# A change to a kernel

A Trainium2 kernel in raw Bass. Each change is traced through the code before it is run; then its result is given, and at the end why.

## The kernel

This version passes the check below.

~~~python
from contextlib import ExitStack
import concourse.bass as bass
from concourse import mybir
F32 = mybir.dt.float32
F32R = mybir.dt.float32r
I32 = mybir.dt.int32
ALU = mybir.AluOpType
ACT = mybir.ActivationFunctionType
P = 128
QUAD = 32
QUADS = P // QUAD
LOOKED_UP = [4, 6, 7, 8, 11, 12, 15, 20, 21]
ROWS_K = 125
def runs(features):
    out = []
    for n, f in enumerate(features):
        if out and out[-1][1] + out[-1][2] == f:
            out[-1][2] += 1
        else:
            out.append([n, f, 1])
    return out
def build_tower(nc, ids, ids_by_feature, dense_ctx_t, tables, W1, b1, W2, b2, W3, out):
    batch, FEATS = ids.shape
    D = tables[0].shape[1]
    TILES = batch // P
    CTX = dense_ctx_t.shape[0]
    H1, H2 = W2.shape
    H1C, H2C = H1 // P, H2 // P
    SLOTS = (FEATS - 1 + 1) // QUADS + 1
    MOVED_SLOTS = 3
    K_SLOTS = SLOTS - MOVED_SLOTS
    SHORT = QUADS * MOVED_SLOTS - 2
    GAP = QUAD - SHORT
    assert QUADS * 2 * MOVED_SLOTS - 2 <= GAP
    FIRST_SLOT = [1, 1, 0, 0]
    CTX_ROWS = CTX // 2
    assert CTX_ROWS <= SHORT
    gathered_features = [f for f in range(FEATS) if f not in LOOKED_UP]
    FGROUPS = [gathered_features[n:n + 4] for n in range(0, len(gathered_features), 4)]
    NFG = len(FGROUPS)
    NK = len(LOOKED_UP)
    CH = tables[LOOKED_UP[0]].shape[0] // ROWS_K
    SPRAY = 120
    RING = 3
    DVE_CH = CH - 1
    SG = QUADS
    UNITG = 8
    UNITS = P // (SG * UNITG)
    WIDTH = SG * (FEATS - 1)
    ROWS = QUAD * (SG - 1) + FEATS
    with ExitStack() as ctx:
        def sb(name, shape, dt=F32):
            return ctx.enter_context(nc.sbuf_tensor(name, shape, dt))
        def pb(name, shape):
            return ctx.enter_context(nc.psum_tensor(name, shape, F32))
        def sem(name):
            return ctx.enter_context(nc.semaphore(name))
        ids_sb = sb("ids_sb", [P, TILES, FEATS], I32)
        emb = sb("emb", [P, TILES, sum(map(len, FGROUPS)), D])
        embT = sb("embT", [P, TILES, P, QUAD])
        table = sb("table", [P, RING, CH, D])
        idrow = sb("idrow", [P, RING, batch], I32)
        idrel = sb("idrel", [P, 2, batch])
        hi = sb("hi", [P, 2, CH, D], F32R)
        lo = sb("lo", [P, 2, CH, D], F32R)
        onehot = sb("onehot", [P, 2, CH, batch], F32R)
        base_i = sb("base_i", [P, 1], I32)
        base_f = sb("base_f", [P, 1])
        pairs = sb("pairs", [P, 2, SLOTS, P])
        w1_sb = sb("w1_sb", [P, K_SLOTS, H1])
        w2_sb = sb("w2_sb", [P, H1C, H2])
        w3_sb = sb("w3_sb", [P, H2C])
        b1_sb = sb("b1_sb", [P, H1C])
        b2_sb = sb("b2_sb", [P, H2C])
        h1T = sb("h1T", [P, H1C, P])
        h2T = sb("h2T", [P, H2C, P])
        y_sb = sb("y_sb", [P, TILES])
        ident = sb("ident", [P, P])
        warm = sb("warm", [P, 1])
        chunk = sb("chunk", [P, 1])
        near = sb("near", [P, batch])
        tr_ps = pb("tr_ps", [P, 2, 4, P])
        gram_ps = pb("gram_ps", [P, 2, UNITG, P])
        acc = pb("acc", [P, 2, 4 * P])
        ids_loaded = sem("ids_loaded")
        table_loaded = [sem(f"table_loaded{r}") for r in range(RING)]
        gathered = [sem(f"gathered{g}") for g in range(NFG)]
        w1_zeroed = sem("w1_zeroed")
        pads_zeroed = sem("pads_zeroed")
        ident_zero = sem("ident_zero")
        ident_ready = sem("ident_ready")
        base_i_ready = sem("base_i_ready")
        base_f_ready = sem("base_f_ready")
        idrel_ready = sem("idrel_ready")
        near_ready = sem("near_ready")
        chunk_ready = sem("chunk_ready")
        weights_loaded = sem("weights_loaded")
        w1_loaded = sem("w1_loaded")
        onehot_by_dve = sem("onehot_by_dve")
        onehot_by_act = sem("onehot_by_act")
        hi_ready = sem("hi_ready")
        lo_ready = sem("lo_ready")
        looked_up = sem("looked_up")
        vectors_out = sem("vectors_out")
        transposed = sem("transposed")
        embT_by = [sem("embT_by_dve"), sem("embT_by_act")]
        gram_done = sem("gram_done")
        pairs_by_dve = sem("pairs_by_dve")
        pairs_by_act = sem("pairs_by_act")
        rows_moved = [sem("rows_moved0"), sem("rows_moved1")]
        pairs_zeroed = sem("pairs_zeroed")
        ctx_loaded = sem("ctx_loaded")
        h1_done = sem("h1_done")
        relu1_by_act = sem("relu1_by_act")
        relu1_by_dve = sem("relu1_by_dve")
        h2_done = sem("h2_done")
        relu2_by_act = sem("relu2_by_act")
        relu2_by_dve = sem("relu2_by_dve")
        y_done = sem("y_done")
        y_copied = sem("y_copied")
        stored = sem("stored")
        def tr(t, groups):
            return [("transposes", t, g) for g in groups] if t < TILES else []
        STEPS = tr(1, range(NK - 1 - NFG, NFG - 1)) + [("gram", 0, 0), ("gram", 0, 1)]
        STEPS += tr(1, [NFG - 1]) + [("gram", 0, 2), ("gram", 0, 3)]
        for t in range(1, TILES - 1):
            STEPS += [("gram", t, 0), ("gram", t, 1)] + tr(t + 1, [0]) + [("gram", t, 2), ("h1", t - 1, None)]
            STEPS += tr(t + 1, [1]) + [("h2", t - 1, None), ("gram", t, 3)] + tr(t + 1, [2]) + [("y", t - 1, None)]
            STEPS += tr(t + 1, range(3, NFG))
        t = TILES - 1
        STEPS += [("gram", t, u) for u in range(UNITS)]
        STEPS += [("h1", t - 1, None), ("h2", t - 1, None), ("h1", t, None), ("y", t - 1, None),
                  ("h2", t, None), ("y", t, None)]
        MOVES = QUADS
        IN_LOOKUPS = [(0, g) for g in range(NFG)] + [(1, g) for g in range(NK - 1 - NFG)]
        def tr_index(t, g):
            return t * NFG + g
        def h2_ps(t, m):
            return acc[:, m, 2 * P:3 * P] if t < TILES - 2 else gram_ps[:, 0, 4 * m, :]
        def y_ps(t):
            return acc[:, 1, 3 * P + t:3 * P + t + 1] if t < TILES - 2 else gram_ps[:, 1, 0, t:t + 1]
        block = ctx.enter_context(nc.Block())
        @block.sync
        def _(sp):
            def load_table(k):
                f, r = LOOKED_UP[k], k % RING
                if k >= RING:
                    sp.wait_ge(lo_ready, k - RING + 1)
                src = tables[f].rearrange("(k c) d -> k c d", c=CH)
                sp.dma_start(idrow[0:ROWS_K, r, :],
                             ids_by_feature[f].partition_broadcast(ROWS_K)).then_inc(table_loaded[r], 16)
                sp.dma_start(table[0:SPRAY, r, :, :], src[0:SPRAY, :, :]).then_inc(table_loaded[r], 16)
                sp.dma_start(table[SPRAY:ROWS_K, r, :, :], src[SPRAY:, :, :]).then_inc(table_loaded[r], 16)
            sp.dma_start(ids_sb[:, :, :], ids.rearrange("(p t) f -> p t f", t=TILES)).then_inc(ids_loaded, 16)
            for k in range(RING):
                load_table(k)
            def load_context(t):
                for q in range(2):
                    sp.dma_start(pairs[QUAD * q:QUAD * q + CTX_ROWS, t % 2, 0, :],
                                 dense_ctx_t[CTX_ROWS * q:CTX_ROWS * (q + 1), t, :]).then_inc(ctx_loaded, 16)
            sp.dma_start(b1_sb[:, :], b1).then_inc(weights_loaded, 16)
            sp.dma_start(b2_sb[:, :], b2).then_inc(weights_loaded, 16)
            sp.dma_start(w3_sb[:, :], W3).then_inc(weights_loaded, 16)
            for k in range(RING, NK):
                load_table(k)
            sp.wait_ge(w1_zeroed, 1)
            row = 0
            for j in range(1, FEATS):
                a, q = divmod(j + 1, QUADS)
                at = QUAD * q + (GAP if a < MOVED_SLOTS else 0)
                sp.dma_start(w1_sb[at:at + j, a if a < MOVED_SLOTS else a - MOVED_SLOTS, :],
                             W1[row:row + j, :]).then_inc(w1_loaded, 16)
                row += j
            for q in range(2):
                sp.dma_start(w1_sb[QUAD * q + GAP:QUAD * q + GAP + CTX_ROWS, 0, :],
                             W1[row:row + CTX_ROWS, :]).then_inc(w1_loaded, 16)
                row += CTX_ROWS
            sp.dma_start(w2_sb[:, :, :], W2.rearrange("(c k) n -> k c n", k=P)).then_inc(weights_loaded, 16)
            sp.wait_ge(pairs_zeroed, 1)
            load_context(0)
            load_context(1)
            for t in range(TILES):
                sp.wait_ge(pairs_by_dve, UNITS * (t + 1))
                sp.wait_ge(pairs_by_act, UNITS * (t + 1))
                sp.wait_ge(ctx_loaded, 16 * 2 * min(t + 2, TILES))
                for q in range(QUADS):
                    sp.dma_start(pairs[QUAD * q + GAP:QUAD * (q + 1), t % 2, MOVED_SLOTS:2 * MOVED_SLOTS, :],
                                 pairs[QUAD * q:QUAD * q + SHORT, t % 2, 0:MOVED_SLOTS, :]).then_inc(rows_moved[t % 2], 16)
                if t + 2 < TILES:
                    sp.wait_ge(rows_moved[t % 2], 16 * MOVES * (t // 2 + 1))
                    load_context(t + 2)
            sp.wait_ge(y_copied, 2)
            sp.dma_start(out.rearrange("(p t) o -> p (t o)", t=TILES), y_sb[:, :]).then_inc(stored, 16)
            sp.wait_ge(stored, 16)
        @block.gpsimd
        def _(pool):
            nc.gpsimd.iota(base_i[:, :], pattern=[[0, 1]], base=0, channel_multiplier=-CH).then_inc(base_i_ready, 1)
            nc.gpsimd.memset(ident[:, :], 0.0).then_inc(ident_zero, 1)
            pool.wait_ge(ident_zero, 1)
            nc.gpsimd.affine_select(out=ident[:, :], in_=ident[:, :], compare_op=ALU.not_equal, fill=1.0,
                                    base=0, pattern=[[-1, P]], channel_multiplier=1).then_inc(ident_ready, 1)
            nc.gpsimd.memset(w1_sb[:, :, :], 0.0).then_inc(w1_zeroed, 1)
            pool.wait_ge(ids_loaded, 16)
            for t in range(TILES):
                n = 0
                for g, group in enumerate(FGROUPS):
                    if t > 0:
                        pool.wait_ge(gathered[g], 16 * len(group) * t)
                    for f in group:
                        pool.indirect_dma_start(emb[:, t, n, :], None, tables[f],
                                                bass.IndirectOffsetOnAxis(ids_sb[:, t, f:f + 1], 0),
                                                ).then_inc(gathered[g], 16)
                        n += 1
        @block.tensor
        def _(pe):
            def transposes(t, g):
                n = tr_index(t, g)
                pe.wait_ge(gathered[g], 16 * len(FGROUPS[g]) * (t + 1))
                if n >= 2:
                    pe.wait_ge(embT_by[n % 2], n // 2)
                first = sum(map(len, FGROUPS[:g]))
                for k in range(len(FGROUPS[g])):
                    last = nc.tensor.transpose(tr_ps[:, n % 2, k, :], emb[:, t, first + k, :], ident[:, :])
                last.then_inc(transposed, 1)
            def look_up(k):
                b = k % 2
                pe.wait_ge(hi_ready, k + 1)
                if k >= 2:
                    pe.wait_ge(vectors_out, k - 1)
                for c in range(CH):
                    if c < DVE_CH:
                        pe.wait_ge(onehot_by_dve, DVE_CH * k + c + 1)
                    else:
                        pe.wait_ge(onehot_by_act, k + 1)
                    nc.tensor.matmul(acc[:, b, :], hi[0:ROWS_K, b, c, :], onehot[0:ROWS_K, b, c, :],
                                     start=(c == 0), stop=False)
                pe.wait_ge(lo_ready, k + 1)
                for c in range(CH):
                    last = nc.tensor.matmul(acc[:, b, :], lo[0:ROWS_K, b, c, :], onehot[0:ROWS_K, b, c, :],
                                            start=False, stop=(c == CH - 1))
                last.then_inc(looked_up, 1)
            def gram(t, n):
                if n == 0:
                    groups = tr_index(t + 1, 0)
                    pe.wait_ge(embT_by[0], -(-groups // 2))
                    pe.wait_ge(embT_by[1], groups // 2)
                u = UNITS * t + n
                if u >= 2:
                    pe.wait_ge(pairs_by_dve, u - 1)
                    pe.wait_ge(pairs_by_act, u - 1)
                vectors = embT[:, t, :, :].rearrange("d p f -> d (p f)")
                for g in range(UNITG):
                    p0 = SG * (UNITG * n + g)
                    last = nc.tensor.matmul(gram_ps[0:ROWS, u % 2, g, 0:WIDTH], vectors[:, QUAD * p0:QUAD * p0 + ROWS],
                                            embT[:, t, p0:p0 + SG, 1:FEATS], start=True, stop=True)
                last.then_inc(gram_done, 1)
            def h1(t):
                pe.wait_ge(pairs_by_dve, UNITS * (t + 1))
                pe.wait_ge(pairs_by_act, UNITS * (t + 1))
                pe.wait_ge(w1_loaded, 16 * (FEATS + 1))
                pe.wait_ge(rows_moved[t % 2], 16 * MOVES * (t // 2 + 1))
                for n in range(H1C):
                    for a in range(K_SLOTS):
                        last = nc.tensor.matmul(acc[:, n // 2, P * (n % 2):P * (n % 2 + 1)],
                                                w1_sb[:, a, P * n:P * (n + 1)], pairs[:, t % 2, a + MOVED_SLOTS, :],
                                                start=(a == 0), stop=(a == K_SLOTS - 1))
                    if n % 2 == 1:
                        last.then_inc(h1_done, 1)
            def h2(t):
                pe.wait_ge(weights_loaded, 16 * 4)
                pe.wait_ge(relu1_by_act, t + 1)
                pe.wait_ge(relu1_by_dve, t + 1)
                if t >= TILES - 2:
                    pe.wait_ge(pairs_by_dve, UNITS * TILES)
                    pe.wait_ge(pairs_by_act, UNITS * TILES)
                for m in range(H2C):
                    for c in range(H1C):
                        last = nc.tensor.matmul(h2_ps(t, m), w2_sb[:, c, P * m:P * (m + 1)], h1T[:, c, :],
                                                start=(c == 0), stop=(c == H1C - 1))
                    last.then_inc(h2_done, 1)
            def y(t):
                pe.wait_ge(relu2_by_act, t + 1)
                pe.wait_ge(relu2_by_dve, t + 1)
                for m in range(H2C):
                    last = nc.tensor.matmul(y_ps(t), h2T[:, m, :], w3_sb[:, m:m + 1],
                                            start=(m == 0), stop=(m == H2C - 1))
                last.then_inc(y_done, 1)
            pe.wait_ge(ident_ready, 1)
            for k in range(NK):
                if k >= 1:
                    transposes(*IN_LOOKUPS[k - 1])
                look_up(k)
            pe.wait_ge(vectors_out, NK)
            pe.wait_ge(pads_zeroed, 1)
            for kind, t, arg in STEPS:
                if kind == "transposes":
                    transposes(t, arg)
                elif kind == "gram":
                    gram(t, arg)
                elif kind == "h1":
                    h1(t)
                elif kind == "h2":
                    h2(t)
                else:
                    y(t)
        def move_pairs(copy, t, n, s):
            view = gram_ps[QUAD * s:QUAD * s + FEATS, (UNITS * t + n) % 2, :, :]
            p0 = SG * UNITG * n
            for q in range(QUADS):
                a = FIRST_SLOT[q]
                col = (FEATS - 1) * s + QUADS * a + q - 2
                src = view[:, :, col:col + QUADS * (SLOTS - 1 - a) + 1:QUADS]
                dst = pairs[QUAD * q:QUAD * q + FEATS, t % 2, a:SLOTS, p0 + s:p0 + SG * UNITG:SG]
                last = copy(dst.rearrange("r a g -> r g a"), src)
            return last
        def move_vectors(copy, t, g):
            for k, f, n in runs(FGROUPS[g]):
                last = copy(embT[:, t, :, f:f + n],
                            tr_ps[:, tr_index(t, g) % 2, k:k + n, :].rearrange("d f p -> d p f"))
            return last
        @block.vector
        def _(dve):
            def transposes(t, g):
                if tr_index(t, g) % 2 == 0:
                    dve.wait_ge(transposed, tr_index(t, g) + 1)
                    move_vectors(nc.vector.tensor_copy, t, g).then_inc(embT_by[0], 1)
            nc.vector.memset(chunk[:, :], -float(CH - 1)).then_inc(chunk_ready, 1)
            dve.wait_ge(base_i_ready, 1)
            nc.vector.tensor_copy(base_f[:, :], base_i[:, :]).then_inc(base_f_ready, 1)
            nc.vector.memset(pairs[:, :, 0, :], 0.0)
            nc.vector.memset(pairs[:, :, SLOTS - 1, :], 0.0).then_inc(pairs_zeroed, 1)
            nc.vector.memset(embT[:, :, :, FEATS:QUAD], 0.0).then_inc(pads_zeroed, 1)
            for k in range(NK):
                r, b = k % RING, k % 2
                dve.wait_ge(idrel_ready, k + 1)
                if k >= 2:
                    dve.wait_ge(looked_up, k - 1)
                for c in range(DVE_CH):
                    nc.vector.tensor_scalar(onehot[0:ROWS_K, b, c, :], idrel[0:ROWS_K, b, :], float(c), None,
                                            ALU.is_equal).then_inc(onehot_by_dve, 1)
                dve.wait_ge(hi_ready, k + 1)
                nc.vector.tensor_tensor(lo[0:ROWS_K, b, :, :], table[0:ROWS_K, r, :, :], hi[0:ROWS_K, b, :, :],
                                        ALU.subtract).then_inc(lo_ready, 1)
                if k >= 2:
                    transposes(*IN_LOOKUPS[k - 2])
            transposes(*IN_LOOKUPS[NK - 2])
            for kind, t, arg in STEPS:
                if kind == "transposes":
                    transposes(t, arg)
                elif kind == "gram":
                    if t >= 2 and arg == 0:
                        dve.wait_ge(h1_done, 2 * (t - 1))
                    dve.wait_ge(gram_done, UNITS * t + arg + 1)
                    for s in (0, 1):
                        last = move_pairs(nc.vector.tensor_copy, t, arg, s)
                    last.then_inc(pairs_by_dve, 1)
                elif kind == "h1":
                    dve.wait_ge(weights_loaded, 16 * 4)
                    dve.wait_ge(h1_done, 2 * t + 2)
                    for n in (2, 3):
                        last = nc.vector.tensor_scalar(h1T[:, n, :], acc[:, 1, P * (n % 2):P * (n % 2 + 1)],
                                                       b1_sb[:, n:n + 1], 0.0, ALU.add, ALU.max)
                    last.then_inc(relu1_by_dve, 1)
                elif kind == "h2":
                    dve.wait_ge(h2_done, 2 * t + 2)
                    nc.vector.tensor_scalar(h2T[:, 1, :], h2_ps(t, 1), b2_sb[:, 1:2], 0.0,
                                            ALU.add, ALU.max).then_inc(relu2_by_dve, 1)
            dve.wait_ge(y_done, TILES)
            n = TILES - 2
            nc.vector.tensor_copy(y_sb[:, n:TILES], gram_ps[:, 1, 0, n:TILES]).then_inc(y_copied, 1)
            nc.vector.tensor_copy(y_sb[:, 0:n], acc[:, 1, 3 * P:3 * P + n]).then_inc(y_copied, 1)
        @block.scalar
        def _(act):
            def transposes(t, g):
                if tr_index(t, g) % 2 == 1:
                    act.wait_ge(transposed, tr_index(t, g) + 1)
                    move_vectors(nc.scalar.copy, t, g).then_inc(embT_by[1], 1)
            def vectors(k):
                act.wait_ge(looked_up, k + 1)
                nc.scalar.copy(embT[:, :, :, LOOKED_UP[k]],
                               acc[:, k % 2, :].rearrange("d (t p) -> d t p", t=TILES)).then_inc(vectors_out, 1)
            act.wait_ge(chunk_ready, 1)
            nc.scalar.activation(warm[:, :], chunk[:, :], ACT.Square)
            act.wait_ge(base_f_ready, 1)
            for k in range(NK):
                r, b = k % RING, k % 2
                act.wait_ge(table_loaded[r], 16 * 3 * (k // RING + 1))
                if k >= 2:
                    act.wait_ge(looked_up, k - 1)
                nc.scalar.activation(idrel[0:ROWS_K, b, :], idrow[0:ROWS_K, r, :], ACT.Identity,
                                     bias=base_f[0:ROWS_K, :]).then_inc(idrel_ready, 1)
                nc.scalar.copy(hi[0:ROWS_K, b, :, :], table[0:ROWS_K, r, :, :]).then_inc(hi_ready, 1)
                act.wait_ge(idrel_ready, k + 1)
                nc.scalar.activation(near[0:ROWS_K, :], idrel[0:ROWS_K, b, :], ACT.Square,
                                     bias=chunk[0:ROWS_K, :]).then_inc(near_ready, 1)
                act.wait_ge(near_ready, k + 1)
                nc.scalar.activation(onehot[0:ROWS_K, b, CH - 1, :], near[0:ROWS_K, :], ACT.Relu,
                                     bias=1.0, scale=-1.0).then_inc(onehot_by_act, 1)
                if k >= 1:
                    vectors(k - 1)
                if k >= 2:
                    transposes(*IN_LOOKUPS[k - 2])
            transposes(*IN_LOOKUPS[NK - 2])
            vectors(NK - 1)
            for kind, t, arg in STEPS:
                if kind == "transposes":
                    transposes(t, arg)
                elif kind == "gram":
                    if t >= 2 and arg == 0:
                        act.wait_ge(h1_done, 2 * (t - 1))
                    act.wait_ge(gram_done, UNITS * t + arg + 1)
                    for s in (2, 3):
                        last = move_pairs(nc.scalar.copy, t, arg, s)
                    last.then_inc(pairs_by_act, 1)
                elif kind == "h1":
                    act.wait_ge(weights_loaded, 16 * 4)
                    act.wait_ge(h1_done, 2 * t + 1)
                    for n in (0, 1):
                        last = nc.scalar.activation(h1T[:, n, :], acc[:, 0, P * n:P * (n + 1)], ACT.Relu,
                                                    bias=b1_sb[:, n:n + 1])
                    last.then_inc(relu1_by_act, 1)
                elif kind == "h2":
                    act.wait_ge(h2_done, 2 * t + 1)
                    nc.scalar.activation(h2T[:, 0, :], h2_ps(t, 0), ACT.Relu,
                                         bias=b2_sb[:, 0:1]).then_inc(relu2_by_act, 1)
def kernel(**inputs):
    import numpy as np
    import concourse.bacc as bacc
    from concourse.bass_utils import run_bass_kernel_spmd
    ids, ctx = inputs["ids"], inputs["dense_ctx"]
    tiles = ids.shape[0] // P
    laid = {
        "ids": ids,
        "ids_by_feature": ids.reshape(P, tiles, -1).transpose(2, 1, 0).reshape(-1, ids.shape[0]),
        "ctx_t": ctx.reshape(P, tiles, -1).transpose(2, 1, 0),
        "W1": inputs["W_top1"],
        "b1": inputs["b_top1"].reshape(-1, P).T,
        "W2": inputs["W_top2"],
        "b2": inputs["b_top2"].reshape(-1, P).T,
        "W3": inputs["W_top3"].reshape(-1, P).T,
    }
    feats = ids.shape[1]
    for f in range(feats):
        laid[f"tbl_{f}"] = inputs[f"tbl_{f}"]
    nc = bacc.Bacc("TRN2", target_bir_lowering=False, num_devices=1)
    arrays, aps = {}, {}
    for name, a in laid.items():
        a = np.ascontiguousarray(a)
        arrays[f"in_{name}"] = a
        aps[name] = nc.dram_tensor(f"in_{name}", a.shape, mybir.dt.from_np(a.dtype), kind="ExternalInput").ap()
    out = nc.dram_tensor("out_y", (ids.shape[0], 1), F32, kind="ExternalOutput").ap()
    build_tower(nc, aps["ids"], aps["ids_by_feature"], aps["ctx_t"], [aps[f"tbl_{f}"] for f in range(feats)],
                aps["W1"], aps["b1"], aps["W2"], aps["b2"], aps["W3"], out)
    r = run_bass_kernel_spmd(nc, [arrays], core_ids=[0])
    return r.results[0]["out_y"]
~~~

## The check

Each version is built for the chip and then run in the instruction-level simulator with its race detector on. The run must end, and the outputs must be finite and agree with the reference within bounds. A version can fail by a data race, a semaphore race, a deadlock, NaN or inf, wrong values, a read of memory that it has not written, or a refusal by the build. The simulator fills memory that was never written with NaN and refuses most reads of bytes that still belong to an earlier tile.

## Change 1, to the kernel above

~~~diff
--- before.py
+++ after.py
@@ -42,12 +42,13 @@
     CH = tables[LOOKED_UP[0]].shape[0] // ROWS_K
     SPRAY = 120
     RING = 3
+    WARM = 12
     DVE_CH = CH - 1
     SG = QUADS
     UNITG = 8
     UNITS = P // (SG * UNITG)
     WIDTH = SG * (FEATS - 1)
-    ROWS = QUAD * (SG - 1) + FEATS
+    ROWS = QUAD * (SG - 1) + FEATS - 1
     with ExitStack() as ctx:
         def sb(name, shape, dt=F32):
             return ctx.enter_context(nc.sbuf_tensor(name, shape, dt))
@@ -125,8 +126,8 @@
         STEPS += tr(1, [NFG - 1]) + [("gram", 0, 2), ("gram", 0, 3)]
         for t in range(1, TILES - 1):
             STEPS += [("gram", t, 0), ("gram", t, 1)] + tr(t + 1, [0]) + [("gram", t, 2), ("h1", t - 1, None)]
-            STEPS += tr(t + 1, [1]) + [("h2", t - 1, None), ("gram", t, 3)] + tr(t + 1, [2]) + [("y", t - 1, None)]
-            STEPS += tr(t + 1, range(3, NFG))
+            STEPS += tr(t + 1, [1]) + [("h2", t - 1, None)] + tr(t + 1, [2]) + [("y", t - 1, None)]
+            STEPS += tr(t + 1, range(3, NFG)) + [("gram", t, 3)]
         t = TILES - 1
         STEPS += [("gram", t, u) for u in range(UNITS)]
         STEPS += [("h1", t - 1, None), ("h2", t - 1, None), ("h1", t, None), ("y", t - 1, None),
@@ -135,10 +136,16 @@
         IN_LOOKUPS = [(0, g) for g in range(NFG)] + [(1, g) for g in range(NK - 1 - NFG)]
         def tr_index(t, g):
             return t * NFG + g
+        def h1_ps(t, n):
+            if t < TILES - 1:
+                return acc[:, n // 2, P * (n % 2):P * (n % 2 + 1)]
+            return acc[:, n, 0:P] if n < 2 else gram_ps[:, 1, 4 * (n - 2), :]
         def h2_ps(t, m):
             return acc[:, m, 2 * P:3 * P] if t < TILES - 2 else gram_ps[:, 0, 4 * m, :]
         def y_ps(t):
-            return acc[:, 1, 3 * P + t:3 * P + t + 1] if t < TILES - 2 else gram_ps[:, 1, 0, t:t + 1]
+            return acc[:, 1, 3 * P + t:3 * P + t + 1] if t < TILES - 2 else tr_ps[:, 0, 0, t:t + 1]
+        def h1_read(t, n):
+            return H1C * t + (n + 1 if t == TILES - 1 else 2 * (n // 2 + 1))
         block = ctx.enter_context(nc.Block())
         @block.sync
         def _(sp):
@@ -240,6 +247,9 @@
                                             start=False, stop=(c == CH - 1))
                 last.then_inc(looked_up, 1)
             def gram(t, n):
+                if t == 0 and n == 0:
+                    pe.wait_ge(vectors_out, NK)
+                    pe.wait_ge(pads_zeroed, 1)
                 if n == 0:
                     groups = tr_index(t + 1, 0)
                     pe.wait_ge(embT_by[0], -(-groups // 2))
@@ -261,37 +271,39 @@
                 pe.wait_ge(rows_moved[t % 2], 16 * MOVES * (t // 2 + 1))
                 for n in range(H1C):
                     for a in range(K_SLOTS):
-                        last = nc.tensor.matmul(acc[:, n // 2, P * (n % 2):P * (n % 2 + 1)],
+                        last = nc.tensor.matmul(h1_ps(t, n),
                                                 w1_sb[:, a, P * n:P * (n + 1)], pairs[:, t % 2, a + MOVED_SLOTS, :],
                                                 start=(a == 0), stop=(a == K_SLOTS - 1))
-                    if n % 2 == 1:
-                        last.then_inc(h1_done, 1)
+                    last.then_inc(h1_done, 1)
             def h2(t):
                 pe.wait_ge(weights_loaded, 16 * 4)
-                pe.wait_ge(relu1_by_act, t + 1)
-                pe.wait_ge(relu1_by_dve, t + 1)
                 if t >= TILES - 2:
                     pe.wait_ge(pairs_by_dve, UNITS * TILES)
                     pe.wait_ge(pairs_by_act, UNITS * TILES)
-                for m in range(H2C):
-                    for c in range(H1C):
+                for c in range(H1C):
+                    if t < TILES - 2 and c == 0:
+                        pe.wait_ge(relu1_by_act, 2 * t + 2)
+                        pe.wait_ge(relu1_by_dve, 2 * t + 2)
+                    elif t >= TILES - 2:
+                        pe.wait_ge(relu1_by_act if c < 2 else relu1_by_dve, 2 * t + c % 2 + 1)
+                    for m in range(H2C):
                         last = nc.tensor.matmul(h2_ps(t, m), w2_sb[:, c, P * m:P * (m + 1)], h1T[:, c, :],
                                                 start=(c == 0), stop=(c == H1C - 1))
-                    last.then_inc(h2_done, 1)
+                        if c == H1C - 1:
+                            last.then_inc(h2_done, 1)
             def y(t):
-                pe.wait_ge(relu2_by_act, t + 1)
-                pe.wait_ge(relu2_by_dve, t + 1)
                 for m in range(H2C):
+                    pe.wait_ge((relu2_by_act, relu2_by_dve)[m], t + 1)
                     last = nc.tensor.matmul(y_ps(t), h2T[:, m, :], w3_sb[:, m:m + 1],
                                             start=(m == 0), stop=(m == H2C - 1))
                 last.then_inc(y_done, 1)
             pe.wait_ge(ident_ready, 1)
+            for _ in range(WARM):
+                nc.tensor.matmul(tr_ps[:, 1, 0, :], ident[:, :], ident[:, :], start=True, stop=True)
             for k in range(NK):
                 if k >= 1:
                     transposes(*IN_LOOKUPS[k - 1])
                 look_up(k)
-            pe.wait_ge(vectors_out, NK)
-            pe.wait_ge(pads_zeroed, 1)
             for kind, t, arg in STEPS:
                 if kind == "transposes":
                     transposes(t, arg)
@@ -304,13 +316,13 @@
                 else:
                     y(t)
         def move_pairs(copy, t, n, s):
-            view = gram_ps[QUAD * s:QUAD * s + FEATS, (UNITS * t + n) % 2, :, :]
+            view = gram_ps[QUAD * s:QUAD * s + FEATS - 1, (UNITS * t + n) % 2, :, :]
             p0 = SG * UNITG * n
             for q in range(QUADS):
                 a = FIRST_SLOT[q]
                 col = (FEATS - 1) * s + QUADS * a + q - 2
                 src = view[:, :, col:col + QUADS * (SLOTS - 1 - a) + 1:QUADS]
-                dst = pairs[QUAD * q:QUAD * q + FEATS, t % 2, a:SLOTS, p0 + s:p0 + SG * UNITG:SG]
+                dst = pairs[QUAD * q:QUAD * q + FEATS - 1, t % 2, a:SLOTS, p0 + s:p0 + SG * UNITG:SG]
                 last = copy(dst.rearrange("r a g -> r g a"), src)
             return last
         def move_vectors(copy, t, g):
@@ -349,25 +361,24 @@
                     transposes(t, arg)
                 elif kind == "gram":
                     if t >= 2 and arg == 0:
-                        dve.wait_ge(h1_done, 2 * (t - 1))
+                        dve.wait_ge(h1_done, H1C * (t - 1))
                     dve.wait_ge(gram_done, UNITS * t + arg + 1)
                     for s in (0, 1):
                         last = move_pairs(nc.vector.tensor_copy, t, arg, s)
                     last.then_inc(pairs_by_dve, 1)
                 elif kind == "h1":
                     dve.wait_ge(weights_loaded, 16 * 4)
-                    dve.wait_ge(h1_done, 2 * t + 2)
                     for n in (2, 3):
-                        last = nc.vector.tensor_scalar(h1T[:, n, :], acc[:, 1, P * (n % 2):P * (n % 2 + 1)],
-                                                       b1_sb[:, n:n + 1], 0.0, ALU.add, ALU.max)
-                    last.then_inc(relu1_by_dve, 1)
+                        dve.wait_ge(h1_done, h1_read(t, n))
+                        nc.vector.tensor_scalar(h1T[:, n, :], h1_ps(t, n), b1_sb[:, n:n + 1], 0.0,
+                                                ALU.add, ALU.max).then_inc(relu1_by_dve, 1)
                 elif kind == "h2":
                     dve.wait_ge(h2_done, 2 * t + 2)
                     nc.vector.tensor_scalar(h2T[:, 1, :], h2_ps(t, 1), b2_sb[:, 1:2], 0.0,
                                             ALU.add, ALU.max).then_inc(relu2_by_dve, 1)
             dve.wait_ge(y_done, TILES)
             n = TILES - 2
-            nc.vector.tensor_copy(y_sb[:, n:TILES], gram_ps[:, 1, 0, n:TILES]).then_inc(y_copied, 1)
+            nc.vector.tensor_copy(y_sb[:, n:TILES], tr_ps[:, 0, 0, n:TILES]).then_inc(y_copied, 1)
             nc.vector.tensor_copy(y_sb[:, 0:n], acc[:, 1, 3 * P:3 * P + n]).then_inc(y_copied, 1)
         @block.scalar
         def _(act):
@@ -407,18 +418,17 @@
                     transposes(t, arg)
                 elif kind == "gram":
                     if t >= 2 and arg == 0:
-                        act.wait_ge(h1_done, 2 * (t - 1))
+                        act.wait_ge(h1_done, H1C * (t - 1))
                     act.wait_ge(gram_done, UNITS * t + arg + 1)
                     for s in (2, 3):
                         last = move_pairs(nc.scalar.copy, t, arg, s)
                     last.then_inc(pairs_by_act, 1)
                 elif kind == "h1":
                     act.wait_ge(weights_loaded, 16 * 4)
-                    act.wait_ge(h1_done, 2 * t + 1)
                     for n in (0, 1):
-                        last = nc.scalar.activation(h1T[:, n, :], acc[:, 0, P * n:P * (n + 1)], ACT.Relu,
-                                                    bias=b1_sb[:, n:n + 1])
-                    last.then_inc(relu1_by_act, 1)
+                        act.wait_ge(h1_done, h1_read(t, n))
+                        nc.scalar.activation(h1T[:, n, :], h1_ps(t, n), ACT.Relu,
+                                             bias=b1_sb[:, n:n + 1]).then_inc(relu1_by_act, 1)
                 elif kind == "h2":
                     act.wait_ge(h2_done, 2 * t + 1)
                     nc.scalar.activation(h2T[:, 0, :], h2_ps(t, 0), ACT.Relu,
~~~

### Trace

**Step 1. The diff, hunk by hunk.**
- `WARM = 12` added. `ROWS` loses one row.
- `STEPS`: `("gram", t, 3)` goes to the end of each middle tile's list.
- `h1_ps`, `h1_read` are new. `y_ps` for late tiles moves from `gram_ps` to `tr_ps[:, 0, 0, t]`.
- The `vectors_out` and `pads_zeroed` waits move into `gram(0, 0)`.
- `h1` increments `h1_done` once per n, four per tile.
- `h2` loops c outside m, with split `relu1` waits.
- `y` waits for one `relu2` semaphore per m.
- WARM matmuls write `tr_ps[:, 1, 0, :]`.
- `move_pairs` moves `FEATS - 1` rows.
- DVE and ACT take new `h1_done` thresholds, and `relu1` increments per n. The `y_sb` copy for the last two tiles reads `tr_ps`.

**Step 2. Sizes.** `acc` holds `4 * P` columns per bank and takes `batch` columns, so batch is 512 and TILES 4. H1C is 4 and H2C is 2 from the relu indices. FEATS is not printed. The highest column `move_pairs` reads for s=3, q=3 must lie under WIDTH, and the `STEPS`/`IN_LOOKUPS` lists must not repeat; FEATS=27 fits: SLOTS=7, WIDTH=104, highest column 78+1+24=103, NFG=5, NK=9. GAP is 22, SHORT 10. PSUM: `tr_ps` 2 banks, `gram_ps` 4, `acc` 2, which is all 8. `acc[:, 0]` is one bank and `acc[:, 1]` another.

**Step 3. Does the dropped row leave bytes unwritten?** With 27 features, ROWS=122 and quadrant 3 holds rows 96..121. `move_pairs` at s=3 reads 96..121, all written. `h1` reads `pairs` slots 3..6 on 128 partitions. Row 26 of slots 3..5 is inside rows 22..31, which the SP moves write. Row 26 of slot 6 is zero from the memset of `SLOTS - 1`. Slots 0..2 are read only at rows 0..9. The largest j is 26, needing rows 0..25. The row was redundant.

**Step 4. WARM.** `pe.wait_ge(ident_ready, 1)` precedes it. Operands are fp32 in SBUF, output 128 columns in one bank. The next writer of `tr_ps` bank 1 is `transposes` with n=1 on PE; the Trainium skill's TensorE page states that matmuls start and complete in program order. ACT reads that bank only after `transposed` reaches 2. No conflict.

**Step 5. Moved waits.** `STEPS` begins with transposes(1,3), which touches `emb` and `tr_ps` and neither `acc` nor `embT`. gram(0,0) then waits for `vectors_out` 9 and `pads_zeroed` before its first read of `embT`. The first write of `acc` after the lookups is h1(0), later still.

**Step 6. New order, tile 1.** gram 1,0; 1,1; tr(2,0); gram 1,2; h1(0); tr(2,1); h2(0); tr(2,2); y(0); tr(2,3); tr(2,4); gram 1,3. gram(1,3) is u=7 and waits for 6 pairs increments, from gram(1,1). h1(1) waits for 8, after gram(1,3) in the list. All three engines walk the same list; SP needs 8 for tile 1 before its moves, and h1(1) comes in tile 2. At gram(2,0) DVE and ACT wait `h1_done` 4, all of h1(0). No cycle appears.

**Step 7. h1 counts.** For t=0, ACT waits 2 for n=0,1 (bank `acc[:, 0]`, while PE may write `acc[:, 1]`), and DVE waits 4. For t=3 the thresholds are 13, 14, 15, 16, and the outputs lie in `acc` 0, `acc` 1, and the two banks of `gram_ps[:, 1]`. Prior readers of `acc` finished, since h2(2) waited for relu1 5, 6 on both engines. Prior readers of `gram_ps[:, 1]` finished through `pairs_by_*` 16 in h1(3).

**Step 8. h2.** For t<2 both relu1 semaphores must reach 2t+2 before c=0, so nobody reads h1 out of the `acc` banks while PE writes there. The two open groups m=0 and m=1 lie in different banks. ACT waits `h2_done` 2t+1 and reads `acc[:, 0]` while PE finishes m=1 in `acc[:, 1]`. For t≥2 the target is `gram_ps[:, 0]`, drained by the 16 pairs waits; before h2(3), y(2) waited for both relu2.

**Step 9. y for late tiles.** `tr_ps[:, 0, 0, t]`: the last even transpose is index 18, and gram(3,0) waited `embT_by[0]` 10. relu2 reads `gram_ps[:, 0]`, another bank. DVE copies after `y_done` 4. Clean.

**Step 10. y for t=0 and t=1.** Here `y_ps(t)` is `acc[:, 1, 3 * P + t:...]`, bank `acc` 1. DVE reads `h2_ps(t, 1)`, which is `acc[:, 1, 2 * P:3 * P]`, the same bank on all four quadrants. The removed lines waited for both `relu2_by_act` and `relu2_by_dve` before any matmul. Now m=0 waits only for `relu2_by_act` at t+1 and then issues a matmul writing bank `acc` 1. `relu2_by_dve` is waited for only before m=1. Question: does another wait imply that the DVE read is finished?

**Step 11. Looking for an indirect order at t=0.** Between h2(0) and y(0), PE runs tr(2,2), index 12, with `embT_by[0]` ≥ 6. Those six increments are indices 0,2,4,6,8,10; index 10 is tr(2,0), which DVE performs before h1(0), thus before its relu2(0). The `gathered` wait comes from the pool. ACT's relu2(0) waits for `h2_done` 1 and earlier work, never for DVE's relu2(0). At t=1, tr(3,2) is index 17: odd, waiting on `embT_by[1]` 8 from ACT, again nothing of DVE's relu2. The m=0 matmul is unordered with the DVE read in both tiles.

**Step 12. Does disjoint width save it?** Columns 256..383 and 384 differ, but the Trainium skill's PSUM page says that two engines on the same bank and quadrant at once raise a collision, even at disjoint columns. The intervening transposes give DVE time, though time is no order. The `h2` code keeps both waits for t<2 for this very bank sharing; `y` does not.

**Step 13. Weighing.** Rows, counts, step order and the last-tile banks close. The one open fault is PE writing bank `acc[:, 1]` in y(0) and y(1) m=0 against DVE's bias-and-relu read of that bank. Values would probably be right, so the forecast is a report of a PSUM bank conflict, first at y(0). The residual doubt is whether the detector judges by ordering or only by overlap in simulated time.

Verdict before the run: it fails with a data race (chance of passing: 17 in 100).

### Result

The version failed with a data race.

~~~text
PsumBankConflict: PSUM bank conflict (core 0): PE WRITE(acc) and the earlier DVE READ(acc) both use PSUM bank 7, partitions 0-31, and nothing orders them: the earlier instruction is DVE instruction #146 and engine PE is only synchronized with DVE instructions through #145.
Prior Instruction I-1272 : DVE TensorScalarPtr wait:S[h2_done]>=2 out=[dt.float32@h2T_set+128:[[256, 128], [1, 128]]] in=[dt.float32@acc_set+768:[[1024, 128], [1, 128]], dt.float32@b2_sb_set+1:[[2, 128], [1, 1]], 0] op0=AluOpType.add reverse0=False op1=AluOpType.max reverse1=False apply_transpose=False is_tensor_scalar_addr=False is_scalar_tensor_tensor=False is_tensor_tensor_scan=False negate_second_output=False  update:S[relu2_by_dve]++1
Current Instruction I-834 :  PE Matmult wait:S[relu2_by_act]>=1 out=[dt.float32@acc_set+896:[[1024, 128], [1, 1]]] in=[dt.float32@w3_sb_set:[[2, 128], [1, 1]], dt.float32@h2T_set:[[256, 128], [1, 128]]] start_tensor_calc=True stop_tensor_calc=False tile_size=(128, 128) tile_position=(0, 0) 
~~~

## Trying a fix

Step 10 found this. The PE line writes `acc_set+896`, column 384 of `acc[:, 1]`, after `relu2_by_act` 1: y(0), m=0. The DVE line reads `acc_set+768`, columns 256 to 383 of that bank, after `h2_done` 2. PE knows DVE only through #145, not #146.

~~~diff
--- before.py
+++ after.py
@@ -293,4 +293,6 @@
                             last.then_inc(h2_done, 1)
             def y(t):
+                if t < TILES - 2:
+                    pe.wait_ge(relu2_by_dve, t + 1)
                 for m in range(H2C):
                     pe.wait_ge((relu2_by_act, relu2_by_dve)[m], t + 1)
~~~

For tiles 0 and 1 the PE now waits for DVE's read of `acc[:, 1]` before its first matmul there; tiles 2 and 3 keep the split waits, since `y_ps` and `h2_ps` lie in different banks. DVE's increment needs only h2(t), earlier in PE order, so no deadlock arises. The last-tile thresholds 13 to 16 and the `tr_ps` reuse recount cleanly. The remaining risk is a fault that the stop at y(0) hid. Chance of passing: 92 in 100.

The patched version passed the check.

The pass confirms that waiting for `relu2_by_dve` closes the reported conflict, and that the stop at y(0) hid no fault that the check reports in the patched version. It was not run on a chip. The patch cures the fault. It gives up the overlap of the m=0 matmul with DVE's `relu2` for tiles 0 and 1, where the m=1 wait becomes redundant. "needs only h2(t)" is too narrow: DVE also has earlier steps in its list, which depend on loads and earlier PE work.

## Why change 1 failed

The rule comes from the message and the Trainium skill's PSUM page: engines must be ordered by bank and quadrant, disjoint columns included. The original kernel was protected by waiting for both semaphores before any `y` matmul. By that page an actual overlap on a chip raises `PSUM_COLLISION` and can corrupt the DVE read. Nothing in the code excludes it, though whether the timing meets on a chip is not run.

The trace in hindsight. The forecast was right, and by the right cause. Steps 10 and 11 decided it and hold: the first set `y_ps` beside `h2_ps(t, 1)`, the second ruled out an indirect order. Step 13's doubt, whether the detector judges by ordering or by overlap in time, is settled: the message says "nothing orders them". It also confirms y(0) as the first place. The same fault at y(1) was not reached in the failing version. Step 2 rested on an unprinted value, FEATS=27, but the finding does not depend on it. The closed steps on rows, counts and the last tile's banks agree with the patched version, which keeps those edits and passes.

To carry over. When a joint wait on two engines is split so that each matmul waits only for its own operand, check which PSUM bank and quadrants that matmul writes, and that every earlier read or write of them by another engine, whatever its columns, is still ordered before the matmul, directly or through other waits.
